# A change to a kernel

A Trainium2 kernel in raw Bass. Each change is traced through the code before it is run; then its result is given, and at the end why.

## The inputs

From the reference program:

~~~python
kernel_name = 'mk_audio_tower_d2_tok_aud1d768_r4_3c252b'
~~~

The reference program's inputs, by name, type and shape:

~~~text
x: float32 [8, 120000]
L0_tok_conv_w0: float32 [128, 1, 10]
L0_tok_ln_g0: float32 [128]
L0_tok_ln_b0: float32 [128]
L0_tok_conv_w1: float32 [128, 128, 3]
L0_tok_ln_g1: float32 [128]
L0_tok_ln_b1: float32 [128]
L0_tok_conv_w2: float32 [128, 128, 3]
L0_tok_ln_g2: float32 [128]
L0_tok_ln_b2: float32 [128]
L0_tok_conv_w3: float32 [128, 128, 3]
L0_tok_ln_g3: float32 [128]
L0_tok_ln_b3: float32 [128]
L0_tok_conv_w4: float32 [128, 128, 3]
L0_tok_ln_g4: float32 [128]
L0_tok_ln_b4: float32 [128]
L0_tok_conv_w5: float32 [128, 128, 2]
L0_tok_ln_g5: float32 [128]
L0_tok_ln_b5: float32 [128]
L0_tok_conv_w6: float32 [128, 128, 2]
L0_tok_ln_g6: float32 [128]
L0_tok_ln_b6: float32 [128]
L0_tok_fln_g: float32 [128]
L0_tok_fln_b: float32 [128]
L0_tok_proj_w: float32 [128, 192]
L0_tok_proj_b: float32 [192]
L0_attn_log_A_real: float32 [128]
L0_attn_A_imag: float32 [128]
L0_attn_B_re: float32 [128, 192]
L0_attn_B_im: float32 [128, 192]
L0_attn_C_re: float32 [192, 128]
L0_attn_C_im: float32 [192, 128]
L0_attn_D: float32 [192]
L0_attn_log_dt: float32 [128]
L0_ffn_gate_w: float32 [192, 4]
L0_ffn_gate_b: float32 [4]
L0_ffn_gate_center: float32 [4]
L0_ffn_w1: float32 [4, 192, 768]
L0_ffn_b1: float32 [4, 768]
L0_ffn_w2: float32 [4, 768, 192]
L0_ffn_b2: float32 [4, 192]
L1_attn_ln_g: float32 [192]
L1_attn_ln_b: float32 [192]
L1_attn_Wi: float32 [192, 384]
L1_attn_bi: float32 [384]
L1_attn_Wf_conv: float32 [192, 192, 3]
L1_attn_bf_conv: float32 [192]
L1_attn_af: float32 [192]
L1_attn_bf: float32 [192]
L1_attn_cf: float32 [192]
L1_attn_df: float32 [192]
L1_attn_Wb_conv: float32 [192, 192, 3]
L1_attn_bb_conv: float32 [192]
L1_attn_ab: float32 [192]
L1_attn_bb: float32 [192]
L1_attn_cb: float32 [192]
L1_attn_db: float32 [192]
L1_attn_Wo: float32 [192, 192]
L1_attn_bo: float32 [192]
L1_ffn_phi: float32 [64, 16, 192]
L1_ffn_ln_g: float32 [64, 192]
L1_ffn_ln_b: float32 [64, 192]
L1_ffn_w1: float32 [64, 192, 384]
L1_ffn_b1: float32 [64, 384]
L1_ffn_w2: float32 [64, 384, 192]
L1_ffn_b2: float32 [64, 192]
~~~

## The kernel

This version passes the check below. Parts that the changes do not touch are left out, as marked.

~~~python
import concourse.bass as bass
from concourse import mybir
from contextlib import ExitStack
F32 = mybir.dt.float32
BF16 = mybir.dt.bfloat16
I32 = mybir.dt.int32
ALU = mybir.AluOpType
ACT = mybir.ActivationFunctionType
AX = mybir.AxisListType
P = 128
B = 8
SAMPLES = 120000
# ... lines 13 to 18 left out
HALF = POS // 2
# ... lines 20 to 26 left out
def view(ap, dims, offset=0):
    return bass.AP(ap.tensor, ap.offset + offset, [list(ap.ap[0])] + [list(d) for d in dims])
def bcast(ap, n):
    return bass.AP(ap.tensor, ap.offset, [list(d) for d in ap.ap] + [[0, n]])
# ... lines 31 to 37 left out
INPUT_OF = {1: 0, 2: 1, 3: 2, 4: 3}
def setup(nc, T, S, io):
    with nc.Block() as block:
        @block.sync
        def _(sp):
# ... lines 43 to 46 left out
            sp.dma_start(T["CT"][:, :, :], io["CT"]).then_inc(S["readout_loaded"], 16)
            sp.wait_ge(S["gram_ready"], 1)
            sp.wait_ge(S["pool_zero"], 1)
# ... lines 50 to 58 stand in the diff
                sp.dma_start(view(T[name][:], [[1, n]]), src).then_inc(S["rows_loaded"], 16)
            sp.wait_ge(S["cols_loaded"], 16)
            sp.wait_ge(S["small_loaded"], 16 * 14)
            sp.wait_ge(S["rows_loaded"], 16 * 2)
        @block.gpsimd
        def _(pool):
            pool.memset(T["ident"][:, :], 0.0).then_inc(S["ident_zero"], 1)
            pool.wait_ge(S["ident_zero"], 1)
            pool.affine_select(out=T["ident"][:, :], in_=T["ident"][:, :], compare_op=ALU.not_equal,
                               fill=1.0, base=0, pattern=[[-1, P]], channel_multiplier=1)\
                .then_inc(S["ident_ready"], 1)
# ... lines 70 to 75 stand in the diff
            pool.memset(T["h"][:, :, :], 0.0)
        @block.vector
        def _(dve):
            dve.wait_ge(S["w0_loaded"], 16)
            dve.reduce_sum(T["w0mean"][:, :], T["w0T"][:, :], axis=AX.X).then_inc(S["dve"], 1)
# ... lines 81 to 102 left out
            dve.reduce_sum(T["wmean"][:, :], T["wt"][:, :, :], axis=AX.X).then_inc(S["dve"], 1)
# ... lines 104 to 118 left out
        def _(act):
            act.wait_ge(S["ident_ready"], 1)
            act.activation(T["identb"][:, :], T["ident"][:, :], ACT.Copy).then_inc(S["identb_ready"], 1)
# ... lines 122 to 131 left out
def stream(nc, T, S, io):
# ... lines 133 to 159 left out
    def products(pe, e, in_the_middle=None):
        layer, half, bank, _, _, _ = e
        src = lbuf[INPUT_OF[layer]]
        for t in range(tiles(layer)):
            if t == 2 and in_the_middle:
                in_the_middle()
            for k in range(3):
                at = 2 * (512 * half + P * t) + k
# ... lines 168 to 188 left out
    def window_transposes(pe, c):
# ... lines 190 to 192 left out
        for h in range(2):
            at = h * STRIDE0 * HALF
# ... lines 195 to 233 left out
    def gelu0(act, c, i):
        if i == 0:
# ... lines 236 to 238 left out
            act.activation(T["l0"][:, 0:2], T["l0"][:, CHUNK:CHUNK + 2], ACT.Copy).then_inc(S["carried0"], 1)
# ... lines 240 to 276 left out
    def patch_stats(dve, c):
        dve.wait_ge(S["zz_done"], c + 2)
        dve.reduce_sum(T["zs"][:, :], T["zz"][:, :, :], axis=AX.X).then_inc(S["zsum"], 1)
# ... lines 280 to 282 left out
    def split_patches(dve, c, part):
        def at(n):
            return p60[:, :, n * TAPS0:(n + 1) * TAPS0]
        high, middle, low = ([n for n, (a, _) in enumerate(SPLIT) if a == want] for want in range(3))
        if part == 0:
# ... lines 288 to 293 left out
            dve.tensor_copy(at(high[0]), T["scaled"][:, :, :]).then_inc(S["scaled_ready"], 1)
# ... lines 295 to 298 left out
            dve.tensor_copy(at(middle[0]), T["rest"][:, :, :]).then_inc(S["scaled_ready"], 1)
        else:
# ... lines 301 to 304 left out
            dve.tensor_copy(at(middle[1]), at(middle[0])).then_inc(S["scaled_ready"], 1)
# ... lines 306 to 319 left out
    with nc.Block() as block:
# ... lines 321 to 416 left out
        def _(pool):
# ... lines 418 to 423 left out
                    if 2 <= g <= 5:
                        patch_root(pool, j + 2, g - 2)
            for e in TAIL:
# ... lines 427 to 432 stand in the diff
SEQ = TOK * TPB
TILES = B * TPB
N_EXPERT, HID = 4, 768
HC = HID // P
ROUTED = (B * SEQ + N_EXPERT * (P - 1)) // P
SOFT_E, SLOT, SOFT_H = 64, 16, 384
SLOTS = SOFT_E * SLOT
SC = SLOTS // P
SHC = SOFT_H // P
class Link:
    def __init__(self, eng, sem, per_round=0, round_=0):
        self.eng, self.sem, self.base, self.n = eng, sem, round_ * per_round, 0
    def __call__(self, ins):
        self.n += 1
        ins.then_inc(self.sem, 1)
        self.eng.wait_ge(self.sem, self.base + self.n)
def layers56(nc, T, S):
    psY, psT = T["psY"], T["psT"]
    def run(layer, groups, src, src_at, dst, sem):
        gap = 2 * SEQ
        s = {k: S[f"{k}{layer}"] for k in ("in", "conv", "sq", "sum", "var", "rstd", "norm", "turn", "out")}
        with nc.Block() as block:
            @block.tensor
            def _(pe):
# ... lines 457 to 464 left out
                for g in range(groups):
# ... lines 466 to 468 left out
                    for t in range(TPB):
                        for k in range(2):
                            at = 2 * TOK * t + k
# ... lines 472 to 534 left out
def norm_stats(dve, T, S, link, k, get, width):
    for t in range(TPB):
        ins = dve.bn_stats(T["bn"][0:TOK, t, :], get(t))
    link(ins)
    for t in range(TPB):
        ins = dve.bn_aggr(T["mv"][0:TOK, t, :], T["bn"][0:TOK, t, :])
# ... lines 541 to 547 left out
def norm_apply(dve, T, get, out):
    for t in range(TPB):
        ins = dve.tensor_scalar(out(t), get(t), T["mv"][0:TOK, t, 0:1], T["nrstd"][0:TOK, t:t + 1],
# ... lines 551 to 554 left out
def tokens(nc, T, S):
    pA, pB, pC, pD = T["ps"][4:6], T["ps"][1], T["ps"][2], T["ps"][3]
    nTok, nCh = T["tA"], T["tB"]
    with nc.Block() as block:
# ... lines 559 to 592 left out
        def _(dve):
            for b in range(B + 1):
# ... lines 595 to 602 left out
                if b >= 1:
                    dve.wait_ge(S["tok_projected"], b)
                    for t in range(TPB):
                        o = pC[0:TOK, t * D:(t + 1) * D] if t < 2 else pD[0:TOK, 0:D]
                        ins = dve.tensor_tensor(htile(T, b - 1, t), o, T["rows"][0:TOK, 0, :], ALU.add)
                    ins.then_inc(S["tok_out"], 1)
# ... lines 609 to 635 left out
def ssm_tables(dve, T, S):
# ... lines 637 to 643 left out
    steps = LEN
    link = Link(dve, S["ssm_link"])
    tt = lambda o, a, b_, op: link(dve.tensor_tensor(o, a, b_, op))
# ... lines 647 to 699 left out
def state_space(nc, T, S):
# ... lines 701 to 706 left out
    with nc.Block() as block:
# ... lines 708 to 735 left out
        def _(act):
            for b in range(B):
# ... lines 738 to 740 left out
                act.activation(uA[:, 0:SEQ], pA[:, 0:SEQ], ACT.Copy).then_inc(S["uT_ready"], 1)
                act.activation(uB[:, 0:SEQ], pB[:, 0:SEQ], ACT.Copy).then_inc(S["uT_ready"], 1)
# ... lines 743 to 757 left out
        def _(dve):
# ... lines 759 to 764 left out
            def add_outputs(b):
                dve.wait_ge(S["y_ready"], b + 1)
                dve.wait_ge(S["ssm_blink"], 2 * (b + 1))
                for t in range(TPB):
                    n = min(TOK, LEN - t * TOK)
                    h = htile(T, b, t)[0:n]
                    ins = dve.tensor_tensor(h, h, pO[t // 2][0:n, (t % 2) * D:(t % 2 + 1) * D], ALU.add)
                ins.then_inc(S["ssm_out"], 1)
            norm(0)
            for b in range(B):
# ... lines 775 to 778 left out
                R, I = pR[:, 0:LEN], pI[:, 0:LEN]
                tt = lambda o, a, b_, op: dve.tensor_tensor(o, a, b_, op)
# ... lines 781 to 784 left out
                ins = tt(m2, R, sin, ALU.mult)
# ... lines 786 to 800 left out
def turn_tiles(pe, T, src, b, pA, pB):
    for t in range(TPB):
        pe.transpose(pA[:, t * TOK:(t + 1) * TOK], src[0:TOK, b % 2, t, 0:D1], T["ident"][0:TOK, 0:TOK])
        mm = pe.transpose(pB[:, t * TOK:(t + 1) * TOK], src[0:TOK, b % 2, t, D2:D], T["ident"][0:TOK, 0:TOK])
    return mm
def gate(nc, T, S, io):
# ... lines 807 to 809 left out
    ROOTS = 8
    E = N_EXPERT
# ... lines 812 to 833 stand in the diff
            pool.memset(T["phs"][:, 4 * SLOT:5 * SLOT], -0.5)
            for n in range(TILES // ROOTS):
                s = slice(n * ROOTS, (n + 1) * ROOTS)
# ... lines 837 to 840 left out
        def _(pe):
# ... lines 842 to 850 left out
            def scores(b):
                pe.wait_ge(S["vT_ready"], 2 * (b + 1))
                for t in range(TPB):
                    k, s = TPB * b + t, slice(t * TOK, (t + 1) * TOK)
                    o = pG[0:TOK, k * E:(k + 1) * E]
                    pe.matmul(o, vA[:, b % 2, s], T["gate_wa"][:, :], start=True, stop=False)
                    mm = pe.matmul(o, vB[:, b % 2, s], T["gate_wb"][:, :], start=False, stop=True)
                mm.then_inc(S["scores_ready"], 1)
            turn(0)
            for b in range(B):
                if b + 1 < B:
# ... lines 862 to 868 stand in the diff
            pe.matmul(pN[:, 0:TILES * E], T["one"][0:TOK, :], mask, start=True, stop=True).then_inc(S["ranks_ready"], 1)
        @block.scalar
        def _(act):
            for b in range(B):
# ... lines 873 to 875 left out
                act.activation(vA[:, b % 2, :], pA[:, 0:SEQ], ACT.Copy).then_inc(S["vT_ready"], 1)
                act.activation(vB[:, b % 2, :], pB[:, 0:SEQ], ACT.Copy).then_inc(S["vT_ready"], 1)
# ... lines 878 to 880 left out
        def _(dve):
            link = Link(dve, S["gate_link"], 99, 0)
            h, mv = T["h"], T["fmv"]
            for n in range(TILES // ROOTS):
                s = slice(n * ROOTS, (n + 1) * ROOTS)
                for k in range(n * ROOTS, (n + 1) * ROOTS):
                    ins = dve.bn_stats(T["fbn"][0:TOK, k, :], h[0:TOK, k, :])
                link(ins)
                for k in range(n * ROOTS, (n + 1) * ROOTS):
                    ins = dve.bn_aggr(mv[0:TOK, k, :], T["fbn"][0:TOK, k, :])
# ... lines 891 to 919 left out
            n, upto, steps = T["number"], T["upto"], T["steps"]
            link(dve.tensor_copy(view(n[:, :, :], [[1, TILES * E]]), pN[:, 0:TILES * E]))
            for e in range(E):
                ins = dve.tensor_tensor_scan(upto[:, :, e], T["one"][:, 0:TILES], n[:, :, e], 0.0, ALU.mult, ALU.add)
# ... lines 924 to 932 left out
            at = view(steps[:, TILES:TILES + ROUTED], [[1, ROUTED], [0, E - 1]])
# ... lines 934 to 946 left out
def routed_ffn(nc, T, S, io):
    ps = T["ps"]
    pH, pGT, pX, pO = (ps[0:2], ps[2:4]), ps[4:6], ps[6], ps[7]
# ... lines 950 to 952 left out
    rows = io["sorted"].rearrange("(n p) d -> p n d", p=P)
    outs = io["routed"].rearrange("(n p) d -> p n d", p=P)
    with nc.Block() as block:
        @block.sync
        def _(sp):
            sp.wait_ge(S["scattered"], 16 * TILES)
            for n in range(len(LOADS)):
                s = slice(starts[n], starts[n + 1])
                sp.dma_start(r[:, s, :], rows[:, s, :]).then_inc(S[f"routed_loaded{n}"], 16)
# ... lines 962 to 967 left out
        def _(pool):
# ... lines 969 to 972 left out
            for n, (_, rows) in enumerate(PHI):
                pool.wait_ge(S["phi_sum"], n + 1)
                s = T["phs"]
                pool.tensor_tensor(s[0:rows, (2 + n) * SLOT:(3 + n) * SLOT], s[0:rows, n * SLOT:(n + 1) * SLOT],
                                   s[0:rows, 4 * SLOT:5 * SLOT], ALU.pow).then_inc(S["phi_root"], 1)
        @block.tensor
        def _(pe):
            expert = {}
            def turn_rows(i):
# ... lines 982 to 986 left out
                pe.transpose(pX[:, P:2 * P], r[:, i, D2:D], T["ident"][:, :]).then_inc(S["rows_turned"], 1)
            def up(i):
# ... lines 989 to 992 left out
                for n in range(2):
# ... lines 994 to 996 left out
                    pe.matmul(o, eB[:, i % 2, :], T["w1b"][:, w], start=False, stop=True).then_inc(S["hidden_done"], 1)
            def turn_hidden(i):
                for n in range(2):
# ... lines 1000 to 1002 left out
                    for c in range(HC // 2):
                        at = n * HC // 2 + c
# ... lines 1005 to 1035 left out
        def _(dve):
            def copy_rows(i):
# ... lines 1038 to 1041 left out
                dve.tensor_copy(eB[D2:P, i % 2, :], pX[D2:P, P:2 * P]).then_inc(S["rows_copied"], 1)
# ... lines 1043 to 1053 left out
            for n, (name, rows) in enumerate(PHI):
                phi, sq, s = T[name], T["phq"], T["phs"][0:rows, n * SLOT:(n + 1) * SLOT]
# ... lines 1056 to 1059 left out
            for i in range(ROUTED + 2):
                if i == ROUTED // 2:
                    for n, (name, rows) in enumerate(PHI):
                        dve.wait_ge(S["phi_root"], n + 1)
                        phi = T[name][:, :].rearrange("d (n p) -> d n p", p=SLOT)
# ... lines 1065 to 1073 left out
def two_way_scan(nc, T, S, io):
    ps = T["ps"]
    pA, pB, pX, pC, pO = ps[0], ps[1], [ps[2], ps[3]], [ps[4], ps[5], ps[6]], [ps[7], ps[1]]
    a, xh, nA, nB, xA, xB = T["u"], T["xh"], T["nA"], T["nB"], T["xA"], T["xB"]
    cols = lambda i, m: T["mcol"][:, 3 * i + m:3 * i + m + 1]
    three = lambda i: T["mcol"][:, 3 * i:3 * i + 3]
    BIAS, LOGIT, B_, C_, D_, BB, DB = range(7)
    zA, zB = T["zA"], T["zB"]
    with nc.Block() as block:
        @block.tensor
        def _(pe):
            def inputs(b):
# ... lines 1086 to 1090 left out
                for i in range(4):
# ... lines 1092 to 1094 left out
                    o = pX[k % 2][:, 0:LEN]
                    pe.matmul(o, T["Wia"][:, i, :], nA[:, 0:LEN], start=True, stop=False)
                    pe.matmul(o, T["Wib"][:, i, :], nB[:, 0:LEN], start=False, stop=True).then_inc(S["proj_done"], 1)
            def conv(b, m):
                if m == 0:
                    pe.wait_ge(S["proj_read"], 4 * b + 2)
                if b >= 1:
                    pe.wait_ge(S["conv_read"], 6 * (b - 1) + 2 * (m + 1))
                o = pC[m][:, 0:LEN]
# ... lines 1104 to 1110 stand in the diff
                if b >= 1:
                    pe.wait_ge(S["two_out"], b)
                for t in range(TPB):
                    n = min(TOK, LEN - t * TOK)
                    o = pO[t // 2][0:n, (t % 2) * D:(t % 2 + 1) * D]
                    pe.matmul(o, T["yA"][:, t * TOK:t * TOK + n], T["Woa"][:, :], start=True, stop=False)
                    mm = pe.matmul(o, T["yB"][:, t * TOK:t * TOK + n], T["Wob"][:, :], start=False, stop=True)
# ... lines 1118 to 1126 left out
                conv(b, 2)
            outputs(B - 1)
        @block.scalar
# ... lines 1130 to 1136 stand in the diff
                    act.wait_ge(S["proj_done"], 4 * b)
                act.activation(nA[:, 0:SEQ], pA[:, 0:SEQ], ACT.Identity, bias=T["lncol"][:, 2:3],
                               scale=T["lncol"][:, 0:1]).then_inc(S["n_ready"], 1)
                act.activation(nB[:, 0:SEQ], pB[:, 0:SEQ], ACT.Identity, bias=T["lncol"][:, 3:4],
                               scale=T["lncol"][:, 1:2]).then_inc(S["n_ready"], 1)
# ... lines 1142 to 1145 left out
                bi = lambda i, lo=0, hi=P: T["lncol"][lo:hi, 4 + i:5 + i]
                for i in range(4):
                    k = 4 * b + i
                    act.wait_ge(S["proj_done"], k + 1)
                    src = pX[k % 2]
                    if i == 0:
                        ins = act.activation(xA[:, 1:1 + LEN], src[:, 0:LEN], ACT.Identity, bias=bi(i))
                    elif i == 1:
                        act.activation(xB[0:D2, 1:1 + LEN], src[0:D2, 0:LEN], ACT.Identity, bias=bi(i, 0, D2))
                        ins = act.activation(xB[D2:P, 0:LEN], src[D2:P, 0:LEN], ACT.Identity, bias=bi(i, D2, P))
                    else:
                        ins = act.activation((zA if i == 2 else zB)[:, b % 2, 0:LEN], src[:, 0:LEN], ACT.Silu, bias=bi(i))
                    ins.then_inc(S["proj_read"], 1)
# ... lines 1159 to 1167 left out
        def _(pool):
            pool.memset(T["xA"][:, :], 0.0)
            pool.memset(T["xB"][:, :], 0.0).then_inc(S["zero_ready"], 1)
# ... lines 1171 to 1179 left out
        def _(dve):
            def norm(b):
# ... lines 1182 to 1186 left out
                at = lambda t: a[0:TOK, b % 2, t, :]
# ... lines 1188 to 1191 left out
                norm_apply(dve, T, at, lambda t: xh[0:TOK, 0, t, :]).then_inc(S["xh_ready"], 1)
# ... lines 1193 to 1201 left out
            for b in range(B):
# ... lines 1203 to 1205 left out
                for m, rows, back in ((0, slice(0, P), False), (1, slice(0, P), True),
                                      (2, slice(0, D2), False), (2, slice(D2, P), True)):
                    dve.wait_ge(S["conv_read"], 6 * b + 2 * m + 1)
                    src, dst = bu[rows, m, 0:LEN], s[rows, m, 0:LEN]
                    if back:
                        src, dst = flip(src), flip(dst)
                    ins = dve.tensor_tensor_scan(dst, view(T["mcol"][rows, 3 * LOGIT + m:3 * LOGIT + m + 1], [[0, LEN]]),
# ... lines 1213 to 1215 left out
                for m in range(3):
                    ins = dve.scalar_tensor_tensor(out=s[:, m, 0:LEN], in0=s[:, m, 0:LEN], scalar=cols(C_, m),
# ... lines 1218 to 1228 left out
                link(dve.tensor_tensor(hb, hb, view(T["rows"][0:TOK, 2, :], [[0, TPB], [1, D]]), ALU.add))
# ... lines 1230 to 1232 left out
                for t in range(TPB):
                    n = min(TOK, LEN - t * TOK)
                    ins = dve.tensor_tensor(htile(T, b, t)[0:n], htile(T, b, t)[0:n],
# ... lines 1236 to 1238 left out
def dispatch(nc, T, S, io):
# ... lines 1240 to 1246 left out
        after = k - FIRST
# ... lines 1248 to 1250 left out
        after = max(k - FIRST, 0)
        return PAIRS_B * (after // SC) + min(after % SC, PAIRS_B)
    pX = ps[0:4]
    pT, pE, pC = [ps[4], ps[5]], ps[6], ps[7]
    q, qA, qB, L, EC, EDT, ED, ECT = (T[n] for n in ("q", "qA", "qB", "L", "EC", "EDT", "ED", "ECT"))
    HALVES = SLOTS // 512
    rows = lambda t: min(TOK, LEN - t * TOK)
    with nc.Block() as block:
        @block.tensor
        def _(pe):
# ... lines 1261 to 1296 left out
            def slot_weights_turned(k, at):
                pe.wait_ge(S["edt_ready"], k + 1)
                if pairs_before(at) >= 1:
                    pe.wait_ge(S["ht_read"], 2 * pairs_before(at))
# ... lines 1301 to 1306 left out
            def token_weights_turned(b, c):
# ... lines 1308 to 1310 left out
                for t in range(TPB):
                    mm = pe.transpose(pC[:, t * TOK:(t + 1) * TOK], EC[0:TOK, b % 2, t, c * P:(c + 1) * P],
                                      T["ident"][0:TOK, 0:TOK])
                mm.then_inc(S["ect_turned"], 1)
            def slot_inputs(b, p):
                if p == 0:
                    pe.wait_ge(S["ed_read"], SC * (b + 1))
                for cc in range(2):
                    c = 2 * p + cc
                    for t in range(TPB):
                        mm = pe.matmul(pX[p][:, cc * D:(cc + 1) * D], ED[0:rows(t), b % 2, t, c * P:(c + 1) * P],
                                       q[0:rows(t), b % 3, t, :], start=(t == 0), stop=(t == TPB - 1))
# ... lines 1323 to 1335 stand in the diff
                logits(0, i)
            for k in range(STEPS + 2):
                b, c = k // SC, k % SC
# ... lines 1339 to 1359 left out
        def _(act):
            def copy_q(b):
                act.wait_ge(S["q_turned"], b + 1)
                act.activation(qA[:, b % 2, :], pQ[0][:, 0:SEQ], ACT.Copy).then_inc(S["qT_ready"], 1)
                act.activation(qB[:, b % 2, :], pQ[1][:, 0:SEQ], ACT.Copy).then_inc(S["qT_ready"], 1)
            def read_logits(b, t):
                k = TPB * b + t
                act.wait_ge(S["lg_max"], k + 1)
# ... lines 1368 to 1374 left out
                for half in range(HALVES):
                    w = slice(512 * half, 512 * (half + 1))
                    ins = act.activation(L[0:TOK, b % 2, t, w], pL[t % 2][half][0:TOK, :], ACT.Copy)
                ins.then_inc(S["lg_read"], 1)
            copy_q(0)
            for t in range(TPB):
                read_logits(0, t)
# ... lines 1382 to 1390 stand in the diff
                if b + 1 < B and c == 3:
                    copy_q(b + 1)
                if k < STEPS:
                    act.wait_ge(S["lt_max"], k + 1)
# ... lines 1395 to 1402 left out
                    act.activation(ECT[:, half, place, :], pC[:, 0:SEQ], ACT.Copy).then_inc(S["ect_read"], 1)
# ... lines 1404 to 1416 left out
                        .then_inc(S[f"ect_stored{half}"], 16)
            for half in range(2):
                sp.wait_ge(S[f"ect_stored{half}"], 16 * B)
# ... lines 1420 to 1425 stand in the diff
                if b >= 1:
                    pool.wait_ge(S["xvar"], b)
                    pool.tensor_tensor(T["xrstd"][:, :], T["xv"][:, :], T["minus_half"][:, 0:SC], ALU.pow)\
                        .then_inc(S["xroot"], 1)
        @block.vector
        def _(dve):
            def norm(b):
                link = Link(dve, S["soft_nlink"], 2, b)
                norm_stats(dve, T, S, link, 4 * B + b, lambda t: htile(T, b, t), D)
                norm_apply(dve, T, lambda t: htile(T, b, t), lambda t: q[0:TOK, b % 3, t, :]).then_inc(S["q_ready"], 1)
            def token_max(b, t):
# ... lines 1437 to 1442 left out
                for half in range(HALVES):
                    ins = dve.tensor_reduce(m[:, half:half + 1], pL[t % 2][half][0:TOK, :], AX.X, ALU.max)
                link(ins)
                dve.tensor_reduce(m[:, 2:3], m[:, 0:2], AX.X, ALU.max, negate=True).then_inc(S["lg_max"], 1)
            def slot_sums(b):
                dve.reciprocal(T["rzd"][:, 0:SC], T["zd"][:, SC * b:SC * (b + 1)]).then_inc(S["rzd_ready"], 1)
                dve.wait_ge(S["rzd_ready"], b + 1)
                if b >= 1:
                    dve.wait_ge(S["ht_done"], SC // 2 * b)
# ... lines 1452 to 1464 stand in the diff
                link(ins)
                dve.tensor_scalar(T["xv"][:, :], T["xmv"][:, :, 1], EPS, None, ALU.add).then_inc(S["xvar"], 1)
            def normalise_slot_inputs(b, p):
# ... lines 1468 to 1474 stand in the diff
            for t in range(TPB):
                token_max(0, t)
            def ed_read(k):
# ... lines 1478 to 1481 left out
                last = TPB - 1
                dve.tensor_copy(ED[0:TOK, b % 2, 0:last, c * P:(c + 1) * P],
                                pE[0:TOK, 0:last * P].rearrange("m (t s) -> m t s", s=P))
                dve.tensor_copy(ED[0:rows(last), b % 2, last, c * P:(c + 1) * P], pE[0:rows(last), last * P:TPB * P])\
                    .then_inc(S["ed_read"], 1)
            for k in range(STEPS + 2):
# ... lines 1488 to 1490 left out
                if k < STEPS:
# ... lines 1492 to 1494 left out
                    dve.tensor_reduce(T["ltm"][:, k % 2:k % 2 + 1], pT[k % 2][:, 0:LEN], AX.X, ALU.max, negate=True)\
                        .then_inc(S["lt_max"], 1)
# ... lines 1497 to 1518 left out
RING = 4
MIX_PIECES = 4
MIX_RING = 3
def experts(nc, T, S, io):
    ps = T["ps"]
    pH, pY = [ps[0], ps[1]], [ps[2], ps[3]]
    W = SOFT_H + SHC * D
    n_rows = B * SLOT
# ... lines 1527 to 1533 stand in the diff
        def _(sp):
            for r in range(RING):
                load(sp, r, r)
            def store(sp, n, r):
                sp.wait_ge(S["expert_read"], n + 3)
                dst = bass.AP(io["ys"].tensor, n * SLOT * D, [[SLOTS * D, B], [D, SLOT], [1, D]])
                sp.dma_start(dst, T["ye"][:, r, :]).then_inc(S[f"y_stored{r}"], 16)
            with sp.Fori(0, SOFT_E - 2 * RING + 1, RING) as i:
                for r in range(RING):
# ... lines 1543 to 1547 left out
            for r in range(RING):
                sp.wait_ge(S[f"y_stored{r}"], 16 * SOFT_E // RING + 16)
        @block.gpsimd
        def _(pool):
            for n in range(MIX_RING * MIX_PIECES):
                pool.wait_ge(S["expert_out"], SOFT_E * (n + 1) // (MIX_RING * MIX_PIECES + 1))
# ... lines 1554 to 1584 left out
        def _(act):
            def gelu(n, r):
                act.wait_ge(S["expert_hid"], n + RING + 1)
                act.activation(T["eg"][:, r % 2, :], pH[r % 2][:, 0:SHC * n_rows], ACT.Gelu)\
                    .then_inc(S["expert_act"], 1)
            def copy(n, r, stored):
                act.wait_ge(S["expert_out"], n + 1)
                act.wait_ge(S[f"y_stored{r}"], stored)
                act.activation(T["ye"][:, r, :], pY[r % 2][:, 0:D], ACT.Copy).then_inc(S["expert_read"], 1)
# ... lines 1594 to 1599 left out
            with act.Fori(0, SOFT_E - 2 * RING + 1, RING) as i:
                activations(i)
            activations(SOFT_E - RING, last=True)
        @block.vector
        def _(dve):
            dve.sem_inc(S["expert_hid"], RING)
            dve.sem_inc(S["expert_read"], 2)
            for r in range(RING):
                dve.sem_inc(S[f"y_stored{r}"], 16)
# ... lines 1609 to 1618 stand in the diff
    with nc.Block() as block:
        @block.scalar
        def _(act):
            for b in range(B):
# ... lines 1623 to 1626 left out
                src = bass.AP(io["ys"].tensor, b * SLOTS * D, [[D, P], [P * D, SC], [1, D]])
                act.dma_start(T["yb"][:, b % MIX_RING, :, :], src).then_inc(S[f"mix_loaded{b % MIX_RING}"], 16)
# ... lines 1629 to 1672 left out
def program(nc, io):
    with ExitStack() as ctx:
        def sb(name, shape, dt=F32, on=ctx):
            T[name] = on.enter_context(nc.sbuf_tensor(f"t{len(made)}_" + name, shape, dt))
            made.append(name)
        T, S, made = {}, {}, []
# ... lines 1679 to 1681 left out
        for name in ("nvar nroot tok_link tok_turned tok_normed tok_back tok_affine tok_projected tok_out "
                     "ssm_exp ssm_r ssm_angle ssm_link u_ready u_turned uT_ready ssm_in Bu_ready x_ready "
                     "ssm_out y_ready ssm_nlink ssm_slink ssm_blink rows_loaded weights_loaded small_loaded readout_loaded v_ready "
                     "v_turned vT_ready scores_ready mask_ready "
                     "z_ready ez_ready gate_link xh_ready xh_turned two_out "
# ... lines 1687 to 1693 stand in the diff
            S[name] = ctx.enter_context(nc.semaphore(name))
        early_names = ("wt_loaded w0_loaded gram_ready band_loaded w0_split w60_loaded ident_zero identb_ready "
                       "pool_zero dve w0_centred wt_centred w0c_ready w0c_copied gram_done normed l0_ready "
# ... lines 1697 to 1708 left out
        sb("ident", [P, P])
        sb("minus_half", [P, 8])
        sb("bn", [P, TPB, 6])
        sb("mv", [P, TPB, 2])
        sb("nvar", [P, 4])
        sb("nrstd", [P, 4])
        sb("h", [P, TILES, D])
# ... lines 1716 to 1722 stand in the diff
                sb(name, shape, dt, weights)
            sw("cols", [P, 19])
            sw("rows", [TOK, 3, D])
            sw("gate_row", [TOK, 3 * N_EXPERT])
            sw("proj_w", [P, D])
            sw("CT", [P, 2, D])
            sw("BTa", [P, 2, P])
            sw("BTb", [P, 2, P])
            sw("gate_wa", [P, N_EXPERT])
            sw("gate_wb", [P, N_EXPERT])
# ... lines 1733 to 1845 left out
            with ExitStack() as two:
# ... lines 1847 to 1853 left out
                s2("xB", [P, LEN + 2])
# ... lines 1855 to 1858 left out
                s2("bu", [P, 3, LEN])
                s2("du", [P, 3, LEN])
                s2("scan", [P, 3, LEN])
# ... lines 1862 to 1868 stand in the diff
                def sd(name, shape, dt=F32):
                    sb(name, shape, dt, disp)
                sd("q", [TOK, 3, TPB, D])
                sd("qA", [P, 2, SEQ])
                sd("qB", [P, 2, SEQ])
                sd("L", [TOK, 2, TPB, SLOTS])
                sd("EC", [TOK, 2, TPB, SLOTS])
                sd("EDT", [P, 3, LEN])
                sd("ED", [TOK, 2, TPB, SLOTS])
                sd("ECT", [P, 2, SC // 2, SEQ])
                sd("lgm", [TOK, 2, 3])
# ... lines 1880 to 1886 stand in the diff
                sd("xrstd", [P, SC])
                dispatch(nc, T, S, io)
# ... lines 1889 to 1904 stand in the diff
            sx("o", [TOK, 4, D])
            combine(nc, T, S, io)
def kernel(**inputs):
    import numpy as np
    import concourse.bacc as bacc
    from concourse.bass_utils import run_bass_kernel_spmd as launch
# ... lines 1911 to 1918 stand in the diff
                    + [at("log_A_real"), at("A_imag"), at("log_dt")], axis=1)
    arrays = {"x": x, "conv_w": conv_w, "conv_w0": a["L0_tok_conv_w0"][:, 0, :].T, "cols": cols}
    arrays["proj_w"] = a["L0_tok_proj_w"]
    arrays["rows"] = np.stack([a["L0_tok_proj_b"], at("D"), tw("bo")])
# ... lines 1923 to 1944 stand in the diff
    def mixed(f, b):
        return np.concatenate([f[..., :D1], b[..., :D1], f[..., D1:], b[..., D1:]], axis=-1)
# ... lines 1947 to 1965 stand in the diff
    io = {k: nc.dram_tensor("in_" + k, v.shape, mybir.dt.from_np(v.dtype), kind="ExternalInput").ap()
          for k, v in arrays.items()}
    io["out"] = nc.dram_tensor("out", [B, LEN, D], F32, kind="ExternalOutput").ap()
    for name in ("sorted", "routed"):
        io[name] = nc.dram_tensor(name, [ROUTED * P, D], F32, kind="Internal").ap()
    io["ect"] = nc.dram_tensor("ect", [B, P, SC, SEQ], F32, kind="Internal").ap()
    io["ys"] = nc.dram_tensor("ys", [B, SLOTS, D], F32, kind="Internal").ap()
    program(nc, io)
    r = launch(nc, [{"in_" + k: v for k, v in arrays.items()}], core_ids=[0])
    return r.results[0]["out"]
~~~

## The check

Each version is built for the chip and then run in the instruction-level simulator with its race detector on. The run must end, and the outputs must be finite and agree with the reference within bounds. A version can fail by a data race, a semaphore race, a deadlock, NaN or inf, wrong values, a read of memory that it has not written, or a refusal by the build. The simulator fills memory that was never written with NaN and refuses most reads of bytes that still belong to an earlier tile. The race detector takes semaphore waits and drains, with what follows from them, as order. Queue order serves between TensorE's matmuls and transposes, except in the row-tile case below; on another engine it does not order a compute instruction's write after an earlier compute instruction's read, whatever the distance. It also counts as data races, when nothing orders them, two engines on one PSUM bank and 32-partition quadrant, reads included; two matmuls from different row tiles of one tiling mode into one bank and quadrant; and two Pool instructions in which different Q7 cores both read or both write the same 16 partitions, the cores being counted from each operand's start partition. A wait on an engine's compute instruction covers its earlier compute instructions. Most reads of SBUF or PSUM bytes last written under another tensor's name are refused, padding included.

## Change 1, to the kernel above

~~~diff
--- before.py
+++ after.py
@@ -50,9 +50,10 @@
             for r in range(HALF):
                 sp.dma_start(T["band"][STRIDE0 * r:STRIDE0 * r + TAPS0, TAPS0 * r:TAPS0 * (r + 1)],
                              T["gram"][:, :]).then_inc(S["band_loaded"], 16)
-            for name in ("proj_w", "BTa", "BTb", "gate_wa", "gate_wb", "Wia", "Wib", "Wca", "Wcb",
-                         "Wcc", "Woa", "Wob", "lncol"):
+            for name in ("proj_w", "BTa", "gate_wa", "Wia", "Wca", "Wcb", "Woa", "Wob", "lncol"):
                 sp.dma_start(T[name][:], io[name]).then_inc(S["small_loaded"], 16)
+            for name, rows in (("BTb", HIGH), ("gate_wb", HIGH), ("Wib", HIGH), ("Wcc", HIGH)):
+                sp.dma_start(T[name][rows], io[name]).then_inc(S["small_loaded"], 16)
             sp.dma_start(T["mcol"][:, 0:15], io["mcol"]).then_inc(S["small_loaded"], 16)
             for name, n in (("rows", 3 * D), ("gate_row", 2 * N_EXPERT)):
                 src = bass.AP(io[name].tensor, 0, [[0, TOK], [1, n]])
@@ -70,6 +71,8 @@
             pool.memset(T["band"][:, :], 0.0)
             pool.memset(T["w60"][:, :, :], 0.0).then_inc(S["pool_zero"], 1)
             pool.memset(T["minus_half"][:, :], -0.5)
+            for name, rows in (("BTb", LOW), ("gate_wb", LOW), ("Wib", LOW), ("Wcc", LOW), ("phB", LOW)):
+                pool.memset(T[name][rows], 0.0)
             for name in ("l0", "l1", "l2", "l3"):
                 pool.memset(T[name][:, :], 0.0)
             pool.memset(T["yn"][:, :, :], 0.0)
@@ -427,6 +430,7 @@
                 root(pool, e)
 D = 192
 D1, D2 = 128, D - 128
+LOW, HIGH = slice(0, D2), slice(D2, P)
 LEN = 374
 TOK = 125
 TPB = 3
@@ -812,22 +816,27 @@
     with nc.Block() as block:
         @block.sync
         def _(sp):
-            for name in ("w1a", "w1b", "w2", "b2", "upper", "steps"):
+            for name in ("w1a", "w2", "upper", "steps"):
                 sp.dma_start(T[name][:], io[name]).then_inc(S["weights_loaded"], 16)
-            sp.wait_ge(S["zero_ready"], 1)
+            sp.dma_start(T["w1b"][HIGH, :], io["w1b"][0:D2, :]).then_inc(S["weights_loaded"], 16)
+            sp.wait_ge(S["zero_ready"], 3)
+            sp.dma_start(T["w1b"][0:1, :], io["w1b"][D2:D2 + 1, :]).then_inc(S["weights_loaded"], 16)
+            sp.dma_start(T["b2"][0:1, :], io["b2"]).then_inc(S["weights_loaded"], 16)
             src = bass.AP(T["zero"][:, :].tensor, 0, [[D, P], [0, ROUTED], [1, D]])
             sp.dma_start(io["sorted"].rearrange("(n p) d -> p n d", p=P), src).then_inc(S["cleared"], 16)
             sp.dma_start(T["phA"][:, :], io["phiA"]).then_inc(S["soft_loaded"], 16)
-            sp.dma_start(T["phB"][:, :], io["phiB"]).then_inc(S["soft_loaded"], 16)
+            sp.dma_start(T["phB"][HIGH, :], io["phiB"]).then_inc(S["soft_loaded"], 16)
             sp.dma_start(T["egA"][:, :, :], io["egA"]).then_inc(S["soft_loaded"], 16)
             sp.dma_start(T["egB"][:, :, :], io["egB"]).then_inc(S["soft_loaded"], 16)
             for m in range(P // SLOT):
                 src = bass.AP(io["soft_b2"].tensor, m * D, [[0, SLOT], [P // SLOT * D, SC], [1, D]])
                 sp.dma_start(T["b2s"][m * SLOT:(m + 1) * SLOT, :, :], src).then_inc(S["soft_loaded"], 16)
-            sp.wait_ge(S["weights_loaded"], 6 * 16)
+            sp.wait_ge(S["weights_loaded"], 7 * 16)
             sp.wait_ge(S["soft_loaded"], 16 * (4 + P // SLOT))
         @block.gpsimd
         def _(pool):
+            pool.memset(T["w1b"][LOW, :], 0.0).then_inc(S["zero_ready"], 1)
+            pool.memset(T["b2"][:, :], 0.0).then_inc(S["zero_ready"], 1)
             pool.memset(T["zero"][:, :], 0.0).then_inc(S["zero_ready"], 1)
             pool.memset(T["eB"][:, :, :], 1.0)
             pool.memset(T["one"][:, :], 1.0).then_inc(S["one_ready"], 1)
@@ -862,7 +871,7 @@
                     turn(b + 1)
                 scores(b)
             pe.wait_ge(S["mask_ready"], 1)
-            pe.wait_ge(S["weights_loaded"], 6 * 16)
+            pe.wait_ge(S["weights_loaded"], 7 * 16)
             pe.wait_ge(S["one_ready"], 1)
             mask = view(T["mask"][0:TOK, :, :], [[1, TILES * E]])
             pe.matmul(pR[0:TOK, 0:TILES * E], T["upper"][:, :], mask, start=True, stop=True)
@@ -1104,7 +1113,7 @@
                 for k in range(3):
                     pe.matmul(o, T["Wca"][:, k, m * P:(m + 1) * P], xA[:, k:k + LEN], start=(k == 0), stop=False)
                 pe.matmul(o, T["Wcb"][:, m * P:(m + 1) * P], xB[:, 0:LEN], start=False, stop=False)
-                pe.matmul(o, T["Wcc"][:, m * P:(m + 1) * P], xB[:, 2:2 + LEN], start=False, stop=True)\
+                pe.matmul(o, T["Wcc"][:, m * P:(m + 1) * P], xB[:, 1:1 + LEN], start=False, stop=True)\
                     .then_inc(S["conv2_done"], 1)
             def outputs(b):
                 pe.wait_ge(S["y2_ready"], b + 1)
@@ -1130,7 +1139,7 @@
         def _(act):
             act.activation(three(LOGIT), three(LOGIT), ACT.Exp, scale=-1.0).then_inc(S["sig"], 1)
             act.wait_ge(S["sig"], 3)
-            act.wait_ge(S["zero_ready"], 2)
+            act.wait_ge(S["zero_ready"], 4)
             for b in range(B):
                 act.wait_ge(S["xh_turned"], b + 1)
                 if b >= 1:
@@ -1323,13 +1332,15 @@
                 mm.then_inc(S["xs_done"], 1)
             def slot_inputs_turned(k, chunks):
                 p = k % PAIRS_B
+                if k == 0:
+                    pe.wait_ge(S["xs2_padded"], 1)
                 pe.wait_ge(S["hat_ready"], k + 1)
                 pe.wait_ge(S["ed_read"], chunks)
                 if k >= 1:
                     pe.wait_ge(S["ht_read"], 2 * k)
                 for cc in range(2):
                     pe.transpose(pE[:, cc * P:(cc + 1) * P], T["xs2"][:, p, cc, 0:D1], T["ident"][:, :])
-                    mm = pe.transpose(pE[:, (2 + cc) * P:(3 + cc) * P], T["xs2"][:, p, cc, D2:D], T["ident"][:, :])
+                    mm = pe.transpose(pE[:, (2 + cc) * P:(3 + cc) * P], T["xs2"][:, p, cc, D1:2 * P], T["ident"][:, :])
                 mm.then_inc(S["ht_done"], 1)
             turn(0)
             for i in range(TPB * HALVES):
@@ -1382,9 +1393,9 @@
             def copy_slot_inputs(k):
                 b, p = k // PAIRS_B, k % PAIRS_B
                 act.wait_ge(S["ht_done"], k + 1)
-                for name, r, at in (("H1", 0, 0), ("H2", D2, 2 * P)):
-                    act.activation(view(T[name][r:P, :], [[P, 2 * P // SLOT], [1, SLOT]], 2 * p * (P // SLOT) * P + b * SLOT),
-                                   pE[r:P, at:at + 2 * P].rearrange("d (n s) -> d n s", s=SLOT), ACT.Copy)\
+                for name, r, at in (("H1", P, 0), ("H2", D2, 2 * P)):
+                    act.activation(view(T[name][:, :], [[P, 2 * P // SLOT], [1, SLOT]], 2 * p * (P // SLOT) * P + b * SLOT),
+                                   pE[0:r, at:at + 2 * P].rearrange("d (n s) -> d n s", s=SLOT), ACT.Copy)\
                         .then_inc(S["ht_read"], 1)
             for k in range(STEPS + 2):
                 b, c = k // SC, k % SC
@@ -1420,6 +1431,7 @@
         @block.gpsimd
         def _(pool):
             norm_root(pool, T, S, 4 * B)
+            pool.memset(T["xs2"][:, :, :, D:2 * P], 0.0).then_inc(S["xs2_padded"], 1)
             for b in range(B + 1):
                 if b + 1 < B:
                     norm_root(pool, T, S, 4 * B + b + 1)
@@ -1452,13 +1464,13 @@
             def read_slot_inputs(b, pairs):
                 for p in pairs:
                     dve.wait_ge(S["xs_done"], SC // 2 * b + p + 1)
-                    dve.tensor_tensor(T["xs2"][:, p, :, :], pX[p][:, 0:2 * D].rearrange("s (c d) -> s c d", d=D),
+                    dve.tensor_tensor(T["xs2"][:, p, :, 0:D], pX[p][:, 0:2 * D].rearrange("s (c d) -> s c d", d=D),
                                       bcast(T["rzd"][:, 2 * p:2 * p + 2], D), ALU.mult).then_inc(S["xs_read"], 1)
             def slot_input_stats(b):
                 link = Link(dve, S["xs_link"], 2, b)
                 dve.wait_ge(S["xs_read"], SC // 2 * (b + 1))
                 for c in range(SC):
-                    ins = dve.bn_stats(T["xbn"][:, c, :], T["xs2"][:, c // 2, c % 2, :])
+                    ins = dve.bn_stats(T["xbn"][:, c, :], T["xs2"][:, c // 2, c % 2, 0:D])
                 link(ins)
                 for c in range(SC):
                     ins = dve.bn_aggr(T["xmv"][:, c, :], T["xbn"][:, c, :])
@@ -1468,7 +1480,7 @@
                 dve.wait_ge(S["xroot"], b + 1)
                 for cc in range(2):
                     c = 2 * p + cc
-                    ins = dve.tensor_scalar(T["xs2"][:, p, cc, :], T["xs2"][:, p, cc, :], T["xmv"][:, c, 0:1],
+                    ins = dve.tensor_scalar(T["xs2"][:, p, cc, 0:D], T["xs2"][:, p, cc, 0:D], T["xmv"][:, c, 0:1],
                                             T["xrstd"][:, c:c + 1], ALU.subtract, ALU.mult)
                 ins.then_inc(S["hat_ready"], 1)
             norm(0)
@@ -1527,7 +1539,7 @@
     def load(sp, n, r):
         sp.dma_start(T["w12"][:, r, :], bass.AP(io["w12"].tensor, n * P * W, [[W, P], [1, W]]))\
             .then_inc(S[f"expert_loaded{r}"], 16)
-        sp.dma_start(T["w1x"][D2 - 1:P, r, :], bass.AP(io["w1x"].tensor, n * (D2 + 1) * SOFT_H, [[SOFT_H, D2 + 1], [1, SOFT_H]]))\
+        sp.dma_start(T["w1x"][:, r, :], bass.AP(io["w1x"].tensor, n * (D2 + 1) * SOFT_H, [[SOFT_H, D2 + 1], [1, SOFT_H]]))\
             .then_inc(S[f"expert_loaded{r}"], 16)
     with nc.Block() as block:
         @block.sync
@@ -1609,10 +1621,9 @@
             with dve.Fori(0, SOFT_E - RING + 1, RING) as i:
                 for r in range(RING):
                     dve.wait_ge(S["expert_hid"], i + r + 1)
-                    for name, src, g, rows in (("a1", "H1", "egA", 0), ("a2", "H2", "egB", D2)):
-                        dve.tensor_scalar(T[name][rows:P, r, :], T[src][rows:P, bass.ds((i + r) * n_rows, n_rows)],
-                                          T[g][rows:P, 0, bass.ds(i + r, 1)], T[g][rows:P, 1, bass.ds(i + r, 1)],
-                                          ALU.mult, ALU.add)\
+                    for name, src, g, rows in (("a1", "H1", "egA", P), ("a2", "H2", "egB", D2)):
+                        dve.tensor_scalar(T[name][0:rows, r, :], T[src][:, bass.ds((i + r) * n_rows, n_rows)],
+                                          T[g][:, 0, bass.ds(i + r, 1)], T[g][:, 1, bass.ds(i + r, 1)], ALU.mult, ALU.add)\
                             .then_inc(S["slots_ready"], 1)
 def combine(nc, T, S, io):
     pO = T["ps"][0:2]
@@ -1687,7 +1698,7 @@
                      "n_ready proj_read proj_done conv_read conv2_done y2_ready two_done two_nlink two_link "
                      "sig phi_link phi_sum phi_root q_ready lg_read q_turned qT_ready "
                      "lg_done xs_read edt_ready lt_done ht_read ed_read ed_turned ect_read ect_turned xs_done "
-                     "hat_ready ht_done lg_max lt_max ect_stored0 ect_stored1 xvar xroot soft_nlink lg_link rzd_ready "
+                     "hat_ready xs2_padded ht_done lg_max lt_max ect_stored0 ect_stored1 xvar xroot soft_nlink lg_link rzd_ready "
                      "xs_link rzc_sum expert_out slots_ready expert_hid expert_act expert_read y_stored0 y_stored1 y_stored2 y_stored3 "
                      "soft_loaded mixed mix_out stored0 stored1 stored2 stored3 yb_ready mix_loaded0 mix_loaded1 mix_loaded2 expert_loaded0 "
                      "expert_loaded1 expert_loaded2 expert_loaded3").split():
@@ -1716,7 +1727,7 @@
         sb("phA", [P, SLOTS])
         sb("phB", [P, SLOTS])
         sb("egA", [P, 2, SOFT_E])
-        sb("egB", [P, 2, SOFT_E])
+        sb("egB", [D2, 2, SOFT_E])
         sb("b2s", [P, SC, D])
         with ExitStack() as weights:
             def sw(name, shape, dt=F32):
@@ -1862,7 +1873,7 @@
                 two_way_scan(nc, T, S, io)
         with ExitStack() as soft:
             sb("H1", [P, SOFT_E * P], on=soft)
-            sb("H2", [P, SOFT_E * P], on=soft)
+            sb("H2", [D2, SOFT_E * P], on=soft)
             sb("zc2", [TOK, TILES, 2], on=soft)
             sb("rzc", [TOK, TILES], on=soft)
             with ExitStack() as disp:
@@ -1880,7 +1891,7 @@
                 sd("ltm", [P, 2])
                 sd("zd", [P, SC * B])
                 sd("rzd", [P, SC])
-                sd("xs2", [P, SC // 2, 2, D])
+                sd("xs2", [P, SC // 2, 2, 2 * P])
                 sd("xbn", [P, SC, 6])
                 sd("xmv", [P, SC, 2])
                 sd("xv", [P, SC])
@@ -1889,16 +1900,15 @@
             def sx(name, shape, dt=F32):
                 sb(name, shape, dt, soft)
             sx("w12", [P, RING, SOFT_H + SHC * D])
-            sx("w1x", [P, RING, SOFT_H])
+            sx("w1x", [D2 + 1, RING, SOFT_H])
             sx("a1", [P, RING, P])
-            sx("a2", [P, RING, P])
+            sx("a2", [D2 + 1, RING, P])
             sx("eg", [P, 2, SOFT_H])
             sx("ye", [P, RING, D])
             with nc.Block() as block:
                 @block.gpsimd
                 def _(pool):
                     pool.memset(T["a2"][:, :, :], 1.0)
-                    pool.memset(T["w1x"][0:D2, :, :], 0.0)
             sx("yb", [P, MIX_RING, SC, D])
             sx("ectb", [P, MIX_RING, SC, SEQ])
             experts(nc, T, S, io)
@@ -1911,8 +1921,6 @@
     a = {k: np.asarray(v) for k, v in inputs.items()}
     x = np.concatenate([a["x"].reshape(-1), np.zeros(((CHUNKS + 3) * STEP + WIN - a["x"].size,), a["x"].dtype)])
     conv_w = np.concatenate([a[f"L0_tok_conv_w{l}"].transpose(1, 2, 0) for l in range(1, 7)], axis=1)
-    def last(v):
-        return np.concatenate([np.zeros_like(v[D1:]), v[D1:]])
     at, ff, tw = (lambda n, p=p: a[p + n] for p in ("L0_attn_", "L0_ffn_", "L1_attn_"))
     cols = np.stack([a[f"L0_tok_ln_g{l}"] for l in range(7)] + [a["L0_tok_fln_g"]]
                     + [a[f"L0_tok_ln_b{l}"] for l in range(7)] + [a["L0_tok_fln_b"]]
@@ -1923,22 +1931,19 @@
     arrays["gate_row"] = np.concatenate([ff("gate_b"), ff("gate_center")])
     arrays["CT"] = np.stack([at("C_re").T, at("C_im").T], axis=1)
     BT = np.stack([at("B_re").T, at("B_im").T], axis=1)
-    arrays["BTa"], arrays["BTb"] = BT[:D1], last(BT)
-    arrays["gate_wa"], arrays["gate_wb"] = ff("gate_w")[:D1], last(ff("gate_w"))
-    b2 = ff("b2").reshape(1, N_EXPERT * D)
-    arrays["b2"] = np.concatenate([b2, np.zeros((P - 1, N_EXPERT * D), b2.dtype)])
+    arrays["BTa"], arrays["BTb"] = BT[:D1], BT[D1:]
+    arrays["gate_wa"], arrays["gate_wb"] = ff("gate_w")[:D1], ff("gate_w")[D1:]
+    arrays["b2"] = ff("b2").reshape(1, N_EXPERT * D)
     arrays["upper"] = np.triu(np.ones((TOK, TOK), np.float32), 1)
     arrays["steps"] = np.tile(np.concatenate([P * np.arange(TILES), np.arange(ROUTED)]).astype(np.float32), (P, 1))
     w1 = ff("w1").transpose(1, 0, 2).reshape(D, N_EXPERT * HID)
-    w1b = last(w1)
-    w1b[0] = ff("b1").reshape(N_EXPERT * HID)
-    arrays["w1a"], arrays["w1b"] = w1[:D1], w1b
+    arrays["w1a"], arrays["w1b"] = w1[:D1], np.concatenate([w1[D1:], ff("b1").reshape(1, N_EXPERT * HID)])
     arrays["w2"] = ff("w2").reshape(N_EXPERT * HC, P, D).transpose(1, 0, 2).reshape(P, N_EXPERT * HC * D)
     def halves(v):
         return v[..., :D1], np.concatenate([v[..., D1:], v[..., D1:]], axis=-1)
     Wi, bi = tw("Wi"), tw("bi")
     W = np.stack(halves(Wi[:, :D]) + halves(Wi[:, D:]), axis=1)
-    arrays["Wia"], arrays["Wib"] = W[:D1], last(W)
+    arrays["Wia"], arrays["Wib"] = W[:D1], W[D1:]
     g, g2 = halves(tw("ln_g"))
     b, b2 = halves(tw("ln_b"))
     arrays["lncol"] = np.stack((g, g2, b, b2) + halves(bi[:D]) + halves(bi[D:]), axis=1)
@@ -1947,19 +1952,19 @@
     Wc = mixed(tw("Wf_conv").transpose(1, 2, 0), tw("Wb_conv").transpose(1, 2, 0)[:, ::-1])
     arrays["Wca"] = Wc[:D1]
     arrays["Wcb"] = np.concatenate([Wc[D1:, 0], Wc[D1:, 1]])
-    arrays["Wcc"] = np.concatenate([Wc[D1:, 2], np.zeros_like(Wc[D1:, 2])])
+    arrays["Wcc"] = Wc[D1:, 2]
     arrays["Woa"], arrays["Wob"] = tw("Wo")[:D1], np.concatenate([tw("Wo")[D1:], tw("Wo")[D1:]])
     arrays["mcol"] = np.concatenate([mixed(tw(f), tw(b)).reshape(3, P).T for f, b in
                                      (("bf_conv", "bb_conv"), ("af", "ab"), ("bf", "bb"), ("cf", "cb"), ("df", "db"))],
                                     axis=1)
     so = lambda n: a["L1_ffn_" + n]
     phi = so("phi").transpose(2, 0, 1).reshape(D, SLOTS)
-    arrays["phiA"], arrays["phiB"] = phi[:D1], last(phi)
+    arrays["phiA"], arrays["phiB"] = phi[:D1], phi[D1:]
     arrays["w12"] = np.concatenate([so("w1")[:, :D1], so("w2").reshape(SOFT_E, SHC, P, D).transpose(0, 2, 1, 3)
                                     .reshape(SOFT_E, P, SHC * D)], axis=2)
-    arrays["w1x"] = np.concatenate([so("b1")[:, None], so("w1")[:, D1:]], axis=1)
+    arrays["w1x"] = np.concatenate([so("w1")[:, D1:], so("b1")[:, None]], axis=1)
     eg = np.stack([so("ln_g").T, so("ln_b").T], axis=1)
-    arrays["egA"], arrays["egB"] = eg[:D1], last(eg)
+    arrays["egA"], arrays["egB"] = eg[:D1], eg[D1:]
     arrays["soft_b2"] = so("b2")
     arrays = {k: np.ascontiguousarray(v) for k, v in arrays.items()}
     nc = bacc.Bacc("TRN2", target_bir_lowering=False, num_devices=1)
~~~

### Trace

1. The hunks in order.
- Setup sync: BTb, gate_wb, Wib and Wcc are loaded to partitions 64-127 only.
- Setup Pool: memsets of partitions 0-63 of those four and of phB.
- New names `LOW` and `HIGH`.
- Gate: w1b arrives in two DMAs, b2 as one row. Pool adds two memsets on `zero_ready`; `weights_loaded` waits go from 96 to 112.
- Scan: the Wcc matmul reads `xB[:, 1:1 + LEN]`, and ACT waits for `zero_ready` 4.
- Dispatch: xs2 rows widen to 256, with a Pool memset and `xs2_padded`. The second transpose reads columns 128-255, and the copies to H1/H2 start at partition 0.
- Experts: a2 and w1x have 65 partitions; H2 and egB have 64. The w1x memset goes.
- Host: `last` goes, and the arrays are 64 or 65 rows.

2. Setup DMAs. Is `small_loaded` still 14 increments? Nine names, four HIGH names and mcol make 14, matching `16 * 14`. `T["BTb"][HIGH]` is [64,2,128] and `BT[D1:]` is [64,2,128]. Wib is [64,4,128] on both sides; gate_wb is [64,4]; `Wc[D1:, 2]` has 64 rows. The shapes agree.

3. Setup memsets. They write partitions 0-63 and the DMAs write 64-127, so there is no overlap. They carry no increment, but the readers are in later blocks, as is the case for `pool.memset(T["h"]...)`, and the Block boundary is what orders both. All start at partition 0, so core k keeps its own 16 partitions. phB is allocated by `sb` ahead of the weights stack and lives to the end. Its zeros are written under its own name, and its DMA in gate touches only HIGH. `LOW` is a module name, resolved when setup is called.

4. Gate semaphores. Pool's first three instructions are w1b LOW, b2 and zero, each incrementing `zero_ready` by 1. Sync waits for 3, which needs all three, and only then issues `T["w1b"][0:1, :]` and `T["b2"][0:1, :]`. Both overwrite memset bytes and both are ordered by completion. The HIGH DMA issued before that wait touches partitions 64-127, not memset bytes. Pool waits for nothing before the memsets, so no cycle forms.

5. `weights_loaded`: w1a, w2, upper, steps (4), w1b HIGH (5), w1b row 0 (6), b2 (7). Sync and PE both wait for 7*16 = 112, the full total, so no partial count from DMAs in flight can meet it. Any further wait in the left-out DVE lines cannot be checked. The printed DVE read of pN is behind PE work that itself follows the 112 wait.

6. Contents of w1b. Previously row 0 was b1, rows 1-63 zero and rows 64-127 `w1[D1:]`. Now the memset zeros 0-63, row 0 takes io row 64 (b1), and HIGH takes io rows 0-63. This is identical. b2 has row 0 real and 127 zero rows, also identical.

7. Scan convolution. ACT writes `xB[0:D2, 1:1+LEN]` and `xB[D2:P, 0:LEN]`. In the low half column j holds x[j-1]; in the high half it holds x[j]. Tap 2 needs x[t+1]. Old: low half, column t+2, gives x[t+1]. New: high half, column t+1, gives x[t+1]. At t = 373 the column is 374; the high half is written only in 0-373, so the memset zero stands, which is the right padding. Low rows meet zero weights with finite data. The result is unchanged.

8. `zero_ready` in the scan: 3 from gate plus the xB memset makes 4. Waiting for 4 covers the xB memset and, with it, the earlier xA memset. A wait left at 2 would already have been met; it is 4.

9. xs2 writers. DVE writes `0:D` in `read_slot_inputs`, and reads and rewrites `0:D` in the stats and normalise steps. PE reads 0-127 and 128-255. Who writes 192-255? Pool's memset of `D:2 * P` over all p and cc, before the batch loop. PE's first call has `if k == 0: pe.wait_ge(S["xs2_padded"], 1)`, and every later call follows on the PE queue. Nothing rewrites the padding. DVE's bytes are disjoint from it. Pool's memset sits behind `norm_root(..., 4 * B)`, fed by `norm(0)` on DVE, which does not depend on PE's transposed slots, so no deadlock.

10. Transpose output. `xs2[..., D1:2*P]` is 128 columns, so the output is partitions 0-127 of pE. Partitions 0-63 are features 128-191, and 64-127 are zeros. Columns (2+cc)*128 run to 512, one 2 KiB bank, the same footprint as before. ACT reads `pE[0:64, 256:512]` into H2 and `pE[0:128, 0:256]` into H1, with `ht_read` still +2 per pair. The view takes its partition count from `T[name][:, :]`: 64 for H2 and 128 for H1, equal to the sources. The largest offset is 2*3*8*128 + 7*16 = 6256, plus 15*128 + 15 = 8191, the last H column.

11. Space in dispatch, in bytes per partition, each tensor rounded to 32 (partition count saves nothing). Persistent: ident 512, minus_half 32, bn 96, mv/nvar/nrstd 96, h 18432, phA+phB 8192, egA+egB 1024, b2s 6144, total 34528. H1+H2 65536, zc2 192, rzc 96 bring 100352. Then q 6912, qA+qB 6016, L+EC+ED 73728, EDT 4512, ECT 12000 give 203520. lgm, ltm, zd, rzd 352 give 203872; xs2 8192 gives 212064; xbn, xmv, xv, xrstd 320 give 212384. The Trainium skill's SBUF page gives about 208 KiB usable, about 212,800 bytes. There are about 400 bytes left. Lines 1697 to 1708 and 1733 to 1845 are left out and could hold another persistent tensor, so this fits on the printed lines but narrowly.

12. Experts. Pool sets a2 rows 0-64 to 1.0 in its own block. DVE writes `T["a2"][0:64, r, :]`, leaving row 64 at one. w1x gets 65 rows, the last being b1, so K = 65 adds b1 once. `n * (D2 + 1) * SOFT_H` matches the [64,65,384] array. Every w1x row is loaded, so the removed memset has no reader. Sixty-five rows exceed 64, so this operand still needs the full row height, like the K = 128 one. The PE lines are left out; a `:` index follows the new shape.

13. DVE operands: H2, egB and a2 all start at partition 0 with 64 rows; a1, H1 and egA have 128. Host egB is [64,2,64], matching. No printed use of `last` remains.

14. Weighing. Counts, zero rows and the shifted tap all close. The riskiest new access is PE's read of xs2 columns 192-255, closed by `pe.wait_ge(S["xs2_padded"], 1)`. The remaining doubt is the about 400 bytes of space and unseen slices in the experts matmul. The forecast is a pass.

Verdict before the run: it passes the check (chance of passing: 82 in 100).

### Result

The version passed the check. It also gave the right result on a Trainium2 chip.

## Why change 1 passed

A near version failed with a data race:

~~~text
RaceCondition: Serialization hazard (Pool instruction with Q7 core 4 writing SBUF partitions 64-79 then Pool instruction with Q7 core 0 writing SBUF partitions 64-79): the earlier instruction is Pool instruction #10 and engine Pool is only synchronized with Pool instructions through #5 when the current instruction issues; two Q7 cores both reading, or both writing, the same 16 SBUF partitions at the same time can corrupt data and hang the Pool engine (seen on trn2 hardware). Make the Pool engine wait for the earlier instruction's completion before it issues the current one.
Earlier instruction:
[cut]
~~~

From that version to this one:

~~~diff
--- before.py
+++ after.py
@@ -53,5 +53,5 @@
             for name in ("proj_w", "BTa", "gate_wa", "Wia", "Wca", "Wcb", "Woa", "Wob", "lncol"):
                 sp.dma_start(T[name][:], io[name]).then_inc(S["small_loaded"], 16)
-            for name, rows in (("BTb", HIGH), ("gate_wb", HIGH), ("Wib", HIGH), ("Wcc", LOW)):
+            for name, rows in (("BTb", HIGH), ("gate_wb", HIGH), ("Wib", HIGH), ("Wcc", HIGH)):
                 sp.dma_start(T[name][rows], io[name]).then_inc(S["small_loaded"], 16)
             sp.dma_start(T["mcol"][:, 0:15], io["mcol"]).then_inc(S["small_loaded"], 16)
@@ -72,5 +72,5 @@
             pool.memset(T["w60"][:, :, :], 0.0).then_inc(S["pool_zero"], 1)
             pool.memset(T["minus_half"][:, :], -0.5)
-            for name, rows in (("BTb", LOW), ("gate_wb", LOW), ("Wib", LOW), ("Wcc", HIGH), ("phB", LOW)):
+            for name, rows in (("BTb", LOW), ("gate_wb", LOW), ("Wib", LOW), ("Wcc", LOW), ("phB", LOW)):
                 pool.memset(T[name][rows], 0.0)
             for name in ("l0", "l1", "l2", "l3"):
@@ -1114,5 +1114,5 @@
                     pe.matmul(o, T["Wca"][:, k, m * P:(m + 1) * P], xA[:, k:k + LEN], start=(k == 0), stop=False)
                 pe.matmul(o, T["Wcb"][:, m * P:(m + 1) * P], xB[:, 0:LEN], start=False, stop=False)
-                pe.matmul(o, T["Wcc"][:, m * P:(m + 1) * P], xB[:, 2:2 + LEN], start=False, stop=True)\
+                pe.matmul(o, T["Wcc"][:, m * P:(m + 1) * P], xB[:, 1:1 + LEN], start=False, stop=True)\
                     .then_inc(S["conv2_done"], 1)
             def outputs(b):
@@ -1140,5 +1140,5 @@
             act.activation(three(LOGIT), three(LOGIT), ACT.Exp, scale=-1.0).then_inc(S["sig"], 1)
             act.wait_ge(S["sig"], 3)
-            act.wait_ge(S["zero_ready"], 2)
+            act.wait_ge(S["zero_ready"], 4)
             for b in range(B):
                 act.wait_ge(S["xh_turned"], b + 1)
~~~

The easiest place to break was the new Pool loop in setup: `("Wcc", LOW)` followed by `pool.memset(T[name][rows], 0.0)`. `LOW` is `slice(0, D2)`, so every memset in that loop starts at partition 0. Core k then writes partitions 16k to 16k+15, as it does in the 128-partition memsets around the loop.

The near version had `("Wcc", HIGH)` in this loop and `("Wcc", LOW)` in the load list. Its memset started at partition 64, so Q7 core 0 wrote partitions 64-79. The message names exactly that: core 4 writing 64-79 in Pool instruction #10, then core 0 writing the same partitions, with Pool synchronized only through #5. The loop has no wait between its memsets and the full-height one before them. The earlier instruction's text is cut, so it is likely `pool.memset(T["minus_half"][:, :], -0.5)`, whose core 4 owns 64-79.

The two tensors need not share a byte. The rule that decides is that two Q7 cores must not both write the same 16 partitions without a completion wait or an explicit drain between, the cores being counted from each operand's start partition. It comes from the message and the stated check. The Trainium skill's GPSIMD page adds that consecutive Pool instructions are not a barrier between cores.

The trace in hindsight. The forecast was right. Step 3 decided it: "All start at partition 0, so core k keeps its own 16 partitions" is the reason that this version lacks the fault reported for the near one. The near one also kept `act.wait_ge(S["zero_ready"], 2)`, a wait that step 8 shows would already have been met; the message does not report it. Step 14 ranked the xs2 padding as the riskiest access and left the core map out of its weighing.

Recounted: 14 `small_loaded` increments, 7 * 16 = 112 for `weights_loaded`, 3 + 1 = 4 for `zero_ready`, last H offset 6256 + 1920 + 15 = 8191, and 212384 bytes against about 212,800, leaving about 400.

Step 11 rested on left-out allocations and step 12 on the left-out PE lines of experts; the passing run settles both doubts.

To carry over. When a change adds Pool memsets on part of the partitions, compare each operand's start partition with those of the Pool instructions before and after it, not only the adjacent ones: a start at 64 together with a full-height one puts two Q7 cores on the same 16 partitions unless a completion wait or an explicit drain stands between them.
